# A change to a kernel

A Trainium2 kernel in raw Bass. Each change is traced through the code before it is run; then its result is given, and at the end why.

## The inputs

From the reference program:

~~~python
kernel_name = 'mk_hybrid_d2_jaxref_r8_0c78fb'
~~~

The reference program's inputs, by name, type and shape:

~~~text
L0_attn_a_x: float32 [4, 512, 128]
L0_attn_a_Wq: float32 [4, 128, 128]
L0_attn_a_Wk: float32 [4, 128, 128]
L0_attn_a_Wv: float32 [4, 128, 128]
L0_attn_a_Wo: float32 [4, 128, 128]
L0_attn_a_bo: float32 [4, 128]
L0_attn_a_ln1_g: float32 [4, 128]
L0_attn_a_ln1_b: float32 [4, 128]
L0_attn_a_W1: float32 [4, 128, 512]
L0_attn_a_b1: float32 [4, 512]
L0_attn_a_W2: float32 [4, 512, 128]
L0_attn_a_b2: float32 [4, 128]
L0_attn_a_ln2_g: float32 [4, 128]
L0_attn_a_ln2_b: float32 [4, 128]
L0_attn_b_w_attn: float32 [128, 384]
L0_attn_b_w_proj: float32 [128, 128]
L0_attn_b_embk: float32 [128, 8]
L0_attn_b_embv: float32 [128, 8]
L0_ffn_Wg: float32 [128, 8]
L0_ffn_bg: float32 [8]
L0_ffn_We: float32 [8, 128, 128]
L0_ffn_be: float32 [8, 128]
L1_attn_a_Wq: float32 [128, 128]
L1_attn_a_bq: float32 [128]
L1_attn_a_Wk: float32 [128, 128]
L1_attn_a_bk: float32 [128]
L1_attn_a_Wv: float32 [128, 128]
L1_attn_a_bv: float32 [128]
L1_attn_a_Wo: float32 [128, 128]
L1_attn_a_bo: float32 [128]
L1_attn_a_rel_k_emb: float32 [257, 8]
L1_attn_a_rel_v_emb: float32 [257, 8]
L1_attn_b_Wq: float32 [128, 128]
L1_attn_b_bq: float32 [128]
L1_attn_b_Wk: float32 [128, 128]
L1_attn_b_bk: float32 [128]
L1_attn_b_Wv: float32 [128, 128]
L1_attn_b_bv: float32 [128]
L1_attn_b_k_kernel: float32 [128, 256]
L1_attn_b_k_D: float32 [128]
L1_attn_b_ssm_kernel: float32 [128, 256]
L1_attn_b_D: float32 [128]
L1_attn_b_Wo: float32 [128, 128]
L1_attn_b_bo: float32 [128]
L1_ffn_wqkv: float32 [2, 128, 1536]
L1_ffn_q_scale: float32 [2, 64]
L1_ffn_k_scale: float32 [2, 64]
L1_ffn_wo: float32 [2, 512, 128]
L1_ffn_ln_g: float32 [2, 128]
L1_ffn_ln_b: float32 [2, 128]
L1_ffn_w1: float32 [2, 128, 682]
L1_ffn_b1: float32 [2, 682]
L1_ffn_w2: float32 [2, 341, 128]
L1_ffn_b2: float32 [2, 128]
~~~

## The kernel

This version passes the check below. Parts that the changes do not touch are left out, as marked.

~~~python
from contextlib import ExitStack
import concourse.bass as bass
from concourse import mybir
F32 = mybir.dt.float32
F32R = mybir.dt.float32r
ALU = mybir.AluOpType
ACT = mybir.ActivationFunctionType
AX = mybir.AxisListType
P = 128
C = 4
T = 512
NT = T // P
BANKS = 8
NEG = -1.0e30
EPS = 1e-5
DEPTH_A, DH_A, LOC, BUCKET = 4, 16, 4, 64
NB_A = T // BUCKET
HID_A = 4 * P
HEADS_R, D_R, QG = 16, 8, 8
GROUPS = T // QG
TILES = C * GROUPS
# ... lines 22 to 30 stand in the diff
DEPTH_W, HEADS_W, D_W, WIN = 2, 8, 64, 64
PAIRS = HEADS_W // 2
HID_W, HT_W = 341, 3
TAPS, DFT = 256, 384
FT = DFT // P
def columns(parts):
    at, out = 0, {}
    for name, width in parts:
        out[name] = (at, width)
        at += width
    return out, at
CONST, CONST_W = columns([
    ("ident", 128), ("mean", 128), ("ones", 128), ("pair_ones", 128), ("own_query", 128), ("fold", 128),
# ... lines 44 to 50 left out
WE, WE_W = columns([("experts", EXPERTS * P), ("gate", EXPERTS), ("be", P), ("bg", EXPERTS)])
WR, WR_W = columns([("q", 128), ("k", 128), ("v", 128), ("o", 128), ("bq", 1), ("bk", 1), ("bv", 1), ("bo", 1)])
# ... lines 53 to 58 left out
SLOT = max(WA_W, WE_W, WR_W, WW_W, WH_W)
LOADS = ["A0", "A1", "A2", "A3", "E", "R0", "E", "R1", "W0", "W1", "H", "W0", "W1"]
class Step:
    def __init__(self, kind, n, k, load, stream, norm, updated, shift, affine, rotations, c=0, w=0, i=0, half=0, which=0, conv=0,
                 x="", pt=0, hp=0, src="", via="", dst="", gain=None, table=None, name="", u=0, tile=None):
        self.kind, self.n, self.k = kind, n, k
        self.load, self.stream, self.norm, self.shift = load, stream, norm, shift
# ... lines 66 to 68 left out
        self.half, self.which, self.conv = half, which, conv
        self.x, self.pt, self.hp = x, pt, hp
        self.src, self.via, self.dst = src, via, dst
# ... lines 72 to 110 left out
def make_plan():
    plan, seen, released = [], {}, []
    banks, before, newest = [], [], [-1] * BANKS
    state = {"tile": 0, "stream": 0, "load": -1, "pool": range(BANKS)}
    lane_norm, lane_shift, lane_stream = [-1] * C, [-1] * C, [0] * C
    def add(kind, load=None, **more):
        n = seen.get(kind, 0)
        seen[kind] = n + 1
        lane = more.get("c", 0)
# ... lines 120 to 123 left out
        step = Step(kind, n, state["tile"], load=state["load"] if load is None else load, stream=state["stream"],
                    norm=lane_norm[lane], updated=tuple(lane_stream),
                    shift=lane_shift[lane], affine=seen.get("affine", 0),
# ... lines 127 to 143 left out
    def weights():
# ... lines 145 to 210 left out
        norm(src="outer", via="stream", dst="normed", gain=None, table=None)
# ... lines 212 to 222 left out
        norm(src="outer", via="stream", dst="normed", gain=None, table=None)
# ... lines 224 to 228 left out
    def stage_w():
# ... lines 230 to 235 left out
        for layer in range(DEPTH_W):
# ... lines 237 to 239 left out
            slot, newest_in = [], {}
# ... lines 241 to 265 left out
            for j in range(len(units) + 4):
                c, at = divmod(j, lane_units)
# ... lines 268 to 278 left out
                if 2 <= j <= len(units) + 1:
                    lane, i, hp = units[j - 2]
                    add("w_turn", c=lane, i=i, hp=hp)
                if 3 <= j <= len(units) + 2:
                    lane, i, hp = units[j - 3]
# ... lines 284 to 321 left out
        norm(src="outer", via="stream", dst="normed", gain=None, table=None)
# ... lines 323 to 335 left out
    norm(src="outer", via="stream", dst="inner", gain=None, table=None)
# ... lines 337 to 341 left out
    norm(src="outer", via="stream", dst="inner", gain=None, table=None)
    stage_w()
    stage_h()
    norm(src="outer", via="stream", dst="inner", gain=None, table=None)
# ... lines 346 to 351 left out
        self.which, self.G, self.g = which, G, G % BATCH
        self.at = which * TILES + G
        self.batch = G // BATCH
        self.lane, self.block = divmod(self.batch, NT)
        self.group = BATCH * self.block + self.g
        self.nk = NT if which else self.block + 1
        self.slot = G // QG % 3
        self.cols = slice(QG * (G % QG), QG * (G % QG + 1))
# ... lines 360 to 362 left out
def hybrid_network(nc, ins, scratch, out):
    plan, released, bank_of, tile_before = make_plan()
    ctx = ExitStack()
    with ctx:
        def sb(name, shape, dtype=F32):
            return ctx.enter_context(nc.sbuf_tensor(name, shape, dtype))
        sems = {}
        def sem(name):
            if name not in sems:
                sems[name] = ctx.enter_context(nc.semaphore(name))
            return sems[name]
        bank = [ctx.enter_context(nc.psum_tensor(f"bank{b}", [P, T], F32)) for b in range(BANKS)]
# ... lines 375 to 382 left out
        slots = [sb(f"slot{s}", [P, SLOT]) for s in range(2)]
# ... lines 384 to 394 left out
        def carve(*shape):
            size = 1
            for s in shape:
                size *= s
            a = place[0][:, cursor[0]:cursor[0] + size]
            cursor[0] += size
            assert cursor[0] <= place[1], cursor[0]
            if len(shape) == 1:
                return a
            names = "abcd"[:len(shape)]
            return a.rearrange(f"p ({' '.join(names)}) -> p {' '.join(names)}",
                               **{n: s for n, s in zip(names[1:], shape[1:])})
# ... lines 407 to 413 left out
        TA = carve(2, 2, T)
# ... lines 415 to 427 left out
        rank = carve(16, 8)
        GS = carve(16, 8)
        GST = carve(C * T)
        ACC = carve(2, NT, P)
        cursor[0] = 0
# ... lines 433 to 439 stand in the diff
        cursor[0], place = 0, [halves, WORK_W - LOW]
        A4, AX4 = carve(2, 2, T), carve(2, 2, T)
        B4 = carve(2, T)
        EK_HI, EK_LO = carve(ET_W), carve(ET_W)
        place = [work, WORK_W]
        position_heads = shifted
        key_table = work[:, LOW + 2048:LOW + 2048 + ET_W]
        ET8 = work[0:D_R, LOW + 2048 + ET_W:LOW + 2048 + ET_W + 2 * T]
# ... lines 448 to 453 stand in the diff
        VW = carve(2, NT, T)
        R1, RS, R2 = carve(3, T), carve(3, T), carve(3, T)
        SW, PW = carve(2, 2, 256), carve(3, 2, 256)
        TW = carve(2, T)
        AW = carve(PAIRS, T)
# ... lines 459 to 475 left out
        def k_(name):
            a, w = CONST[name]
            return const[:, a:a + w]
        ident = k_("ident")
        eps_col = k_("eps")
        def wt(step, table_, name, lo=0, width=None):
            a, w = table_[name]
            s = slots[step.load % 2]
            return s[:, a + lo:a + lo + (w if width is None else width)]
        def bc(ap, shape):
            return ap.broadcast_to(shape)
# ... lines 487 to 491 left out
        def tile_of(k):
            return bank[bank_of[k]]
        block = ctx.enter_context(nc.Block())
        def source_ready(eng, s, c):
            if s.via == "shift":
                eng.wait_ge(sem("shift_done"), C * s.shift + c + 1)
            elif s.via == "norm":
                eng.wait_ge(sem("norm_done"), C * (s.norm - (s.kind == "norm_mean")) + c + 1)
            else:
                eng.wait_ge(sem("stream_done"), s.updated[c])
        def reached(eng, name, count):
# ... lines 503 to 511 stand in the diff
                yield T_, st
        def batch_after(T_, lag):
            k, rest = divmod(T_ - lag, BATCH)
            return k if rest == 0 and 0 <= k < BATCHES else None
        def folds_before(which, T_):
            return sum(lag + BATCH * k < T_ for lag in FOLDS[which] for k in range(BATCHES))
        def weights_here(eng, s):
            eng.wait_ge(sem(f"slot{s.load % 2}_loaded"), 16 * (s.load // 2 + 1))
        @block.sync
        def _(sp):
            stage_ends = {}
            for s in plan:
                if s.load >= 0 and s.kind not in ("weights", "tables"):
                    stage_ends[s.load] = s.stream + (s.kind in ("fold", "a_mlp", "expert_out", "r_out", "w_mlp", "h_out"))
            def tables(s):
                if s.which < 2:
                    w = s.which
                    if w == 1:
                        sp.wait_ge(sem("r_head_copied"), BATCHES)
# ... lines 531 to 533 left out
                    sp.dma_start(ET8[0:D_R, lo:lo + rows], ins["embk"][w]).then_inc(sem("embk_loaded"), 16)
# ... lines 535 to 537 left out
                    sp.dma_start(padded[0:first, :], bc(embv[0:1, :], [first, D_R])).then_inc(sem("embv_padded"), 16)
                    sp.dma_start(padded[first:first + rows, :], embv).then_inc(sem("embv_padded"), 16)
                    last = 2 * T - 1 - first - rows
                    sp.dma_start(padded[first + rows:2 * T - 1, :], bc(embv[rows - 1:rows, :], [last, D_R]))\
                        .then_inc(sem("embv_padded"), 16)
                    sp.wait_ge(sem("embk_widened"), 2 * w + 2)
                    for j in range(2 * QG):
                        shift = QG - 1 - j % QG
                        sp.dma_start(key_table[D_R * j:D_R * j + D_R, :], ET8[0:D_R, shift:shift + ET_W])\
                            .then_inc(sem("key_table"), 16)
                    sp.wait_ge(sem("embv_padded"), 48 * (w + 1))
                    sp.dma_start(value_table, bass.AP(padded.tensor, EV_LO * D_R, [[D_R, P], [1, EV_W * D_R]]))\
                        .then_inc(sem("value_table"), 16)
                    sp.dma_start(far_before, bass.AP(padded.tensor, 0, [[0, P], [1, QG * D_R]]))\
                        .then_inc(sem("value_table"), 16)
                    sp.dma_start(far_after, bass.AP(padded.tensor, (2 * T - 1 - QG) * D_R, [[0, P], [1, QG * D_R]]))\
                        .then_inc(sem("value_table"), 16)
                else:
                    sp.wait_ge(sem("r_head_copied"), 2 * BATCHES)
                    sp.dma_start(table[:, 6144:8192], ins["rotary"]).then_inc(sem("rotary_loaded"), 16)
                    sp.dma_start(table[:, 0:6144], ins["dft"]).then_inc(sem("dft_loaded"), 16)
            def weights(s):
                if s.load >= 2:
                    sp.wait_ge(sem("stream_done"), stage_ends[s.load - 2])
                src = ins["w" + s.name]
                sp.dma_start(slots[s.load % 2][:, 0:src.shape[1]], src).then_inc(sem(f"slot{s.load % 2}_loaded"), 16)
            def w_rotate(s):
                sp.wait_ge(sem("w_sin"), s.n + 1)
                step = D_W // 2
                for a in range(0, P, step):
                    to = a ^ step
                    sp.dma_start(R2[to:to + step, s.n % 3, :], RS[a:a + step, s.n % 3, :]).then_inc(sem(f"w_swapped{s.n % 3}"), 16)
# ... lines 570 to 588 left out
        def _(pe):
# ... lines 590 to 594 left out
            def mm(o, l, r, start=True, stop=True):
                return pe.matmul(o, l, r, start=start, stop=stop)
# ... lines 597 to 608 left out
            def norm_mean(s):
                source_ready(pe, s, s.c)
                mm(take(s.k)[:, :], k_("mean"), streams[s.src][:, s.c, :]).then_inc(tile_full, 1)
            def norm_scale(s):
                pe.wait_ge(sem("norm_squared"), s.n + 1)
                mm(take(s.k)[:, :], k_("mean"), squared[:, s.c, :]).then_inc(tile_full, 1)
# ... lines 615 to 625 left out
            def a_context(s):
# ... lines 627 to 634 left out
                for u in range(1, NB_A):
                    dst = o[0:64, (u - 1) * 65:u * 65]
# ... lines 637 to 694 left out
            def gate(s):
                o = take(s.k)
                for c in range(C):
                    pe.wait_ge(sem("norm_done"), C * s.norm + c + 1)
                    for a in range(NT):
                        dst = o[:, (c * NT + a) * 8:(c * NT + a + 1) * 8]
                        mm(dst, normed[:, c, a * P:(a + 1) * P], wt(s, WE, "gate"), stop=False)
                        last = mm(dst, k_("ones")[0:1, :], wt(s, WE, "bg")[0:1, :], start=False)
                last.then_inc(tile_full, 1)
            def gate_turn(s):
                pe.wait_ge(sem("gate_done"), s.n + 1)
                for c in range(C):
                    o = take(s.k + c)
                    for a in range(NT):
                        last = pe.transpose(o[0:8, a * P:(a + 1) * P], GS[:, c * NT + a, :], ident)
# ... lines 710 to 715 left out
            def expert_out(s):
# ... lines 717 to 720 left out
                for a in range(NT):
                    last = mm(o[:, a * P:(a + 1) * P], ACC[:, s.c % 2, a, :], ident, start=False, stop=(a == NT - 1))
# ... lines 723 to 732 left out
            def core(s):
                for k in s.tile:
                    name, count = released[k]
                    pe.wait_ge(sem(name), count)
                pe.wait_ge(sem("r_q_copied"), C * (s.which + 1))
                pe.wait_ge(sem("r_keys_split"), C * (s.which + 1))
                pe.wait_ge(sem("r_values_copied"), C * (s.which + 1))
# ... lines 740 to 745 stand in the diff
                    if t.g % 4 == 0:
                        Q = t.at // 4
# ... lines 748 to 754 stand in the diff
                            last = mm(bank[6][:, :], exact_("repeat")[:, to:to + P], rows_[:, half, Q % 2, :],
                                      start=(half == 0), stop=(half == 1))
                        last.then_inc(sem("r_repeated"), 1)
                def scores(t):
                    Q, o = t.at // 4, bank[t.G % 2]
                    reached(pe, "r_exp", t.at - 1)
                    mine = slice((t.g % 4) * P, (t.g % 4 + 1) * P)
                    for half, keys_ in ((0, KR_HI), (0, KR_LO), (1, KR_HI)):
                        mm(o[:, 0:t.nk * P], A4[:, half, Q % 2, mine], keys_[:, t.lane, 0:t.nk * P],
                           start=(half == 0 and keys_ is KR_HI), stop=False)
                    pe.wait_ge(sem("r_diagonal"), Q + 1)
                    at_table = (T - QG) - t.group * QG
                    for half in range(2):
                        last = mm(o[:, 0:t.nk * P], B4[:, Q % 2, mine], two_tables[half][:, at_table:at_table + t.nk * P],
                                  start=False, stop=(half == 1 and s.which == 1))
                    if s.which == 0:
                        last = mm(o[:, (t.nk - 1) * P:t.nk * P], exact_("causal_query"),
                                  exact_("causal_rows")[:, P - QG - QG * t.g:2 * P - QG - QG * t.g], start=False)
                    last.then_inc(sem("r_scores"), 1)
                def turn(t):
# ... lines 775 to 789 stand in the diff
                        elif apart > 1:
                            rows_ = far_after
# ... lines 792 to 800 stand in the diff
                    if not (0 <= k < BATCHES and part < QG):
                        return
                    lane, block = divmod(k, NT)
                    nk = NT if s.which else block + 1
                    two = sorted((2 * k % 3, (2 * k + 1) % 3))
                    moving = PT[:, two[0]:two[1] + 1:two[1] - two[0]]
                    steps = [(b, i) for b in range(nk) for i in range(4)]
                    if part == 0:
                        pe.wait_ge(sem("r_values_spread"), 4 * (C * s.which + lane) + 4)
                        reached(pe, "r_head_copied", BATCHES * s.which + k)
                    for b, i in steps[-(-part * len(steps) // QG):-(-(part + 1) * len(steps) // QG)]:
                        for strip in range(4):
                            last = mm(bank[7][32 * strip:32 * strip + 32, 0:P], VS[:, b, strip, i, :], moving[:, :, b, 4 * strip + i, :],
                                      start=((b, i) == steps[0]), stop=((b, i) == steps[-1]))
                        if (b, i) == steps[-1]:
                            last.then_inc(sem("r_values"), 1)
                def fold(T_):
                    for half, lag in enumerate(FOLDS[s.which]):
                        k = batch_after(T_, lag)
                        if k is None:
                            continue
                        pe.wait_ge(sem("r_chosen"), base + BATCH * k + QG * (half + 1))
                        if s.which == 0:
                            at_half = halves_of(k)[half]
                            for i in range(4):
                                for strip in range(4):
                                    last = mm(bank[7][32 * strip:32 * strip + 32, at_half:at_half + 64],
# ... lines 828 to 851 stand in the diff
                if s.which:
                    last = mm(o, wt(s, WR, "o"), position_heads[:, s.c, :], start=False)
                last.then_inc(tile_full, 1)
            def w_rotate(s):
                pe.wait_ge(sem("shift_done"), C * s.shift + s.c + 1)
                mm(take(s.k)[:, :], wt(s, WW, s.x, s.pt * P, P), shifted[:, s.c, :]).then_inc(tile_full, 1)
            def w_length(s):
                pe.wait_ge(sem("w_squared"), s.n + 1)
                mm(take(s.k)[:, :], k_("pair_ones"), SQW[:, s.which, :]).then_inc(tile_full, 1)
            def w_value(s):
                mm(take(s.k)[:, :], shifted[:, s.c, s.i * P:(s.i + 1) * P], wt(s, WW, "v")).then_inc(tile_full, 1)
            def w_scores(s):
                pe.wait_ge(sem("w_scaled"), 8 * (s.n // 16) + 2 * s.hp + 2)
                lo = 0 if s.i else WIN
                for a in range(2):
                    rows_ = slice(D_W * a, D_W * a + D_W)
                    mm(take(s.k + a)[:, WIN + lo:256], QW[rows_, s.hp, s.i * P:(s.i + 1) * P],
                       KW[rows_, s.hp, s.i * P - WIN + lo:(s.i + 1) * P]).then_inc(tile_full, 1)
            def w_turn(s):
                pe.wait_ge(sem("w_weighed"), s.n + 1)
                o = take(s.k)
                for a in range(2):
                    for blk in range(0 if s.i else 1, 2):
                        last = pe.transpose(o[:, (2 * a + blk) * P:(2 * a + blk + 1) * P],
                                            PW[:, s.n % 3, a, blk * P:(blk + 1) * P], ident)
# ... lines 877 to 939 left out
            def h_forward(s):
# ... lines 941 to 959 left out
            parts = dict(weights=lambda s: weights_here(pe, s), enter=enter, leave=leave, norm_mean=norm_mean, norm_scale=norm_scale, a_project=a_project, a_context=a_context,
                         a_scores=a_scores, a_turn=a_turn, a_values=a_values, a_out=a_out, a_mlp=a_mlp, gate=gate, gate_turn=gate_turn,
                         expert=expert, expert_out=expert_out, r_project=r_project, core=core, r_out=r_out,
                         w_rotate=w_rotate, w_length=w_length, w_value=w_value, w_scores=w_scores, w_turn=w_turn,
# ... lines 964 to 970 left out
        def _(act):
# ... lines 972 to 979 left out
            def norm_scale(s):
                variance = full(s.k)[:, :]
                act.activation(variance, variance, ACT.Ln, bias=eps_col[:, 0:1]).then_inc(sem("norm_log"), 1)
                act.wait_ge(sem("norm_log"), s.n + 1)
                act.activation(squared[:, s.c, :], variance, ACT.Exp, scale=-0.5).then_inc(sem("norm_rstd"), 1)
            def a_project(s):
# ... lines 986 to 993 left out
                act.activation(EE[:, :, :], EB[:, :, :], ACT.Exp).then_inc(sem("a_linear_exp"), 1)
            def a_context(s):
                copy(QT[0:64, :], full(s.k)[0:64, :]).then_inc(sem("a_q_turned"), 1)
            def a_scores(s):
                i, lo = s.i % 2, (0 if s.w else P)
                for h in range(LOC):
                    act.wait_ge(sem("a_scored"), LOC * s.n + h + 1)
                    last = act.activation(PA[:, i, h, lo:256], SA[:, i, h, lo:256], ACT.Exp, scale=-1.0,
                                          bias=small_a[:, s.i % 4, h:h + 1], accum_out=small_a[:, 4 + s.i % 4, h:h + 1])
                last.then_inc(sem("a_exp"), 1)
            def a_turn(s):
                i = s.i % 2
                src, dst = full(s.k), TA[:, i, 0, :]
                if s.w:
                    copy(dst, src[:, :]).then_inc(sem("a_turned_act"), 1)
                else:
                    copy(dst.rearrange("p (a b t) -> p a b t", a=2, b=2)[:, :, 1, :],
                         src[:, :].rearrange("p (a b t) -> p a b t", a=2, b=2)[:, :, 1, :]).then_inc(sem("a_turned_act"), 1)
            def a_out(s):
                copy(AT, full(s.k)[:, :]).then_inc(sem("a_heads"), 1)
            def a_mlp(s):
                for j in range(4):
                    act.activation(HB[:, s.c, j, :], full(s.k + j)[:, :], ACT.Gelu, bias=wt(s, WA, "b1", j, 1))\
                        .then_inc(sem("a_gelu"), 1)
                act.preload_act_table_set("natural_log_exp_and_others")
            def gate(s):
                act.wait_ge(sem("gate_shifted"), s.n + 1)
                act.activation(GE, GL, ACT.Exp).then_inc(sem("gate_exp"), 1)
# ... lines 1022 to 1024 left out
            def r_project(s):
                act.wait_ge(tile_full, s.k + 2)
                keys_ = KR_HI[:, s.c, :]
                if s.which == 0:
                    act.activation(keys_, tile_of(s.k + 1)[:, :], ACT.Identity, scale=float(D_R) ** -0.5)\
                        .then_inc(sem("r_keys_copied"), 1)
                else:
                    act.activation(keys_, tile_of(s.k + 1)[:, :], ACT.Identity, bias=wt(s, WR, "bk"))\
# ... lines 1033 to 1035 left out
            def core(s):
                def turned(t):
                    act.wait_ge(sem("r_turned"), t.at + 1)
                    m = t.G // QG
                    if t.G % QG == 0 and m >= 3:
                        act.wait_ge(sem("r_values"), BATCHES * s.which + (m - 3) // 2 + 1)
                    copy(PT[:, t.slot, 0:t.nk, :, t.cols].rearrange("p b h q -> p b q h"),
                         bank[2 + t.G % 2][:, 0:t.nk * P].rearrange("p (b q h) -> p b q h", b=t.nk, q=QG))\
                        .then_inc(sem("r_turn_copied"), 1)
# ... lines 1045 to 1055 stand in the diff
                full(s.k)
                act.activation(SQW[:, s.which, :], tile_of(s.k)[:, :], ACT.Square).then_inc(sem("w_squared"), 1)
            def w_length(s):
                act.wait_ge(tile_full, s.k + 1)
                act.activation(tile_of(s.k)[:, :], tile_of(s.k)[:, :], ACT.Ln, bias=eps_col[:, 1:2], scale=2.0 ** 30)\
                    .then_inc(sem("w_log"), 1)
                act.wait_ge(sem("w_log"), s.n + 1)
                reached(act, "w_scaled", s.n - s.i + 1)
                act.activation(RNW[:, s.which, :], tile_of(s.k)[:, :], ACT.Exp, bias=eps_col[:, 2:3], scale=-0.5)\
# ... lines 1065 to 1067 left out
            def w_scores(s):
                lo = 64 if s.i else P
                for a in range(2):
                    act.wait_ge(sem("w_scored"), 2 * s.n + a + 1)
                    last = act.activation(PW[:, s.n % 3, a, lo:256], SW[:, s.n % 2, a, lo:256], ACT.Exp, scale=-1.0,
                                          bias=small_w[:, s.n % 4, a:a + 1], accum_out=small_w[:, s.n % 4, 2 + a:3 + a])
# ... lines 1074 to 1086 left out
            def w_mlp(s):
                for j in range(HT_W):
                    act.activation(GW[:, s.n % 2, j, :], full(s.k + 2 * j)[:, :], ACT.Gelu, bias=wt(s, WW, "b1g", j, 1))\
# ... lines 1090 to 1097 left out
            def h_project(s):
                act.activation(KH[:, s.c, :], full(s.k)[:, :], ACT.Identity, bias=wt(s, WH, "bk")).then_inc(sem("h_projected"), 1)
                act.activation(VH[:, s.c, :], full(s.k + 1)[:, :], ACT.Identity, bias=wt(s, WH, "bv")).then_inc(sem("h_projected"), 1)
                act.activation(QH[:, s.c, :], full(s.k + 2)[:, :], ACT.Identity, bias=wt(s, WH, "bq")).then_inc(sem("h_projected"), 1)
            def h_turn(s):
                copy(KTH[:, s.n % 2, :, :].rearrange("p a t -> p (a t)"), full(s.k)[:, :]).then_inc(sem("h_turned"), 1)
            def h_forward(s):
                for part in range(2):
                    copy(XH[:, s.n % 2, part, :], full(s.k + part)[:, 0:DFT]).then_inc(sem("h_transformed"), 1)
            parts = dict(weights=lambda s: weights_here(act, s), norm_mean=norm_mean, norm_scale=norm_scale, a_project=a_project, a_context=a_context, a_scores=a_scores, a_turn=a_turn,
# ... lines 1108 to 1116 left out
        def _(dve):
# ... lines 1118 to 1125 left out
            def tables(s):
# ... lines 1127 to 1132 left out
                dve.tensor_copy(ET8[:, 0:lo], bc(ET8[:, lo:lo + 1], [D_R, lo])).then_inc(sem("embk_widened"), 1)
# ... lines 1134 to 1141 left out
            def add_residual(s, k, stream, bias=None):
                o = full(k)[:, :]
                if bias is None:
                    step = dve.tensor_tensor(stream[:, s.c, :], o, stream[:, s.c, :], ALU.add)
                else:
                    step = dve.scalar_tensor_tensor(out=stream[:, s.c, :], in0=o, scalar=bias, in1=stream[:, s.c, :],
                                                    op0=ALU.add, op1=ALU.add)
                step.then_inc(sem("stream_done"), 1)
            def fold(s):
# ... lines 1151 to 1157 left out
            def norm_scale(s):
                dst = streams[s.dst][:, s.c, :]
# ... lines 1160 to 1164 left out
                else:
                    dve.tensor_tensor(dst, centered[:, s.c, :], squared[:, s.c, :], ALU.mult).then_inc(sem("norm_done"), 1)
# ... lines 1167 to 1228 left out
            def gate(s):
                v = "p (t e) -> p t e"
                wide = [P, 16, EXPERTS]
                dve.tensor_copy(GG, full(s.k)[:, 0:P].rearrange(v, t=16)).then_inc(sem("gate_copied"), 1)
                dve.wait_ge(sem("gate_copied"), s.n + 1)
                link(dve.tensor_reduce(out=gmax, in_=GG, axis=AX.X, op=ALU.max))
                dve.tensor_tensor(GL, GG, bc(gmax.unsqueeze(2), wide), ALU.subtract).then_inc(sem("gate_shifted"), 1)
                dve.memset(GST, 0.0)
                dve.wait_ge(sem("gate_exp"), s.n + 1)
                link(dve.tensor_reduce(out=gsum, in_=GE, axis=AX.X, op=ALU.add))
                link(dve.reciprocal(gsum, gsum))
                link(dve.tensor_tensor(GG, GE, bc(gsum.unsqueeze(2), wide), ALU.mult))
                square = [P, 16, EXPERTS, EXPERTS]
                other, own = bc(GG.unsqueeze(2), square), bc(GG.unsqueeze(3), square)
                v4 = "p t (e o) -> p t e o"
                dve.tensor_tensor(CMP.rearrange(v4, e=8), other, own, ALU.is_gt)
                link(dve.tensor_tensor(CEQ.rearrange(v4, e=8), other, own, ALU.is_equal))
                link(dve.tensor_tensor(CEQ, CEQ, bc(k_("lower").unsqueeze(1), [P, 16, 64]), ALU.mult))
                link(dve.tensor_tensor(CMP, CMP, CEQ, ALU.add))
                link(dve.tensor_reduce(out=rank, in_=CMP.rearrange(v4, e=8), axis=AX.X, op=ALU.add))
                link(dve.scalar_tensor_tensor(out=GL, in0=rank, scalar=2.0, in1=GG, op0=ALU.is_lt, op1=ALU.mult))
                link(dve.tensor_reduce(out=gsum2, in_=GL, axis=AX.X, op=ALU.add))
                link(dve.reciprocal(gsum2, gsum2))
                dve.tensor_tensor(GS, GL, bc(gsum2.unsqueeze(2), wide), ALU.mult).then_inc(sem("gate_done"), 1)
            def expert(s):
                if s.half == 0 and s.c == 0:
                    dve.wait_ge(sem("gate_done"), s.n // (2 * C) + 1)
                for e in range(EXPERTS):
                    for a in range(2):
# ... lines 1258 to 1261 left out
                        if e == 0:
                            step = dve.tensor_scalar(acc, o, share, None, ALU.mult)
                        else:
                            dve.wait_ge(sem("expert_scaled"), 16 * s.n + 2 * (e - 1) + a + 1)
                            step = dve.scalar_tensor_tensor(out=acc, in0=o, scalar=share, in1=acc, op0=ALU.mult, op1=ALU.add)
                        step.then_inc(sem("expert_scaled"), 1)
            def expert_out(s):
                add_residual(s, s.k, outer)
            def r_project(s):
# ... lines 1271 to 1273 left out
                if s.c == 0:
                    dve.wait_ge(sem("key_table"), 16 * 2 * QG * (s.which + 1))
                    dve.tensor_copy(EK_HI, key_table).then_inc(sem("r_key_halves"), 1)
                    dve.wait_ge(sem("r_key_halves"), 2 * s.which + 1)
                    dve.tensor_tensor(EK_LO, key_table, whole_words(EK_HI), ALU.subtract).then_inc(sem("r_key_halves"), 1)
# ... lines 1279 to 1282 left out
                else:
                    link(dve.tensor_scalar(whole, o, wt(s, WR, "bq"), float(D_R) ** -0.5, ALU.add, ALU.mult))
                link(dve.tensor_copy(QR_HI[:, s.c, :].bitcast(F32R), whole))
                dve.tensor_tensor(QR_LO[:, s.c, :], whole, QR_HI[:, s.c, :], ALU.subtract).then_inc(sem("r_q_copied"), 1)
                dve.wait_ge(sem("r_keys_copied"), C * s.which + s.c + 1)
                scalar, op = (float(D_R) ** -0.5, ALU.mult) if s.which == 0 else (wt(s, WR, "bk"), ALU.add)
                dve.scalar_tensor_tensor(out=KR_LO[:, s.c, :], in0=tile_of(s.k + 1)[:, :], scalar=scalar,
                                         in1=whole_words(KR_HI[:, s.c, :]), op0=op, op1=ALU.subtract).then_inc(sem("r_keys_split"), 1)
# ... lines 1291 to 1297 stand in the diff
                def chosen(t):
                    half = t.G // QG % 2
                    dve.wait_ge(sem("r_embedded"), t.at + 1)
                    if t.G % QG == 0:
                        reached(dve, "r_folded", 2 * BATCHES * s.which + 2 * (t.batch - 1) + half + 1 if t.batch else 0)
                    dve.tensor_tensor(WB[:, half, :, t.cols], bank[4 + t.G % 2][:, 0:P].rearrange("p (h q) -> p h q", h=HEADS_R),
                                      k_("own_query").rearrange("p (h q) -> p h q", h=HEADS_R), ALU.mult)\
                        .then_inc(sem("r_chosen"), 1)
                def diagonal(t):
                    if t.g % 4 == 0:
                        Q = t.at // 4
                        dve.wait_ge(sem("r_repeated"), Q + 1)
                        dve.tensor_tensor(B4[:, Q % 2, :].rearrange("p (a f) -> p a f", a=4),
                                          bank[6][:, :].rearrange("p (a f) -> p a f", a=4),
                                          bc(k_("diag_query").unsqueeze(1), [P, 4, P]), ALU.mult)\
                            .then_inc(sem("r_diagonal"), 1)
                def maxima(t):
                    dve.wait_ge(sem("r_scores"), t.at + 1)
                    dve.tensor_reduce(out=NBR[:, t.G % 4:t.G % 4 + 1], in_=bank[t.G % 2][:, 0:score_columns(t)], axis=AX.X, op=ALU.max,
# ... lines 1317 to 1330 stand in the diff
                        return
                    dve.wait_ge(sem("r_values"), BATCHES * s.which + k + 1)
                    if s.which == 0:
                        dve.wait_ge(sem("r_folded"), 2 * k + 2)
                    lane, block = divmod(k, NT)
                    places = [(0, 0, P)] if halves_of(k)[0] == 0 else [(0, 64, 64), (64, 0, 64)]
                    for to, src, n in places:
                        dst, o = centered[:, lane, block * P + to:block * P + to + n], bank[7][:, src:src + n]
                        if s.which == 0:
                            last = dve.tensor_copy(dst, o)
                        else:
# ... lines 1342 to 1353 stand in the diff
                t = 0 if s.x == "q" else 2
                if s.n == 0:
                    dve.wait_ge(sem("rotary_loaded"), 16)
                reached(dve, "w_scaled", s.n - 2)
                dve.wait_ge(sem("w_squared"), s.n + 1)
# ... lines 1359 to 1367 left out
            def w_scores(s):
                lo = 64 if s.i else P
                for a in range(2):
                    dve.tensor_tensor_reduce(out=SW[:, s.n % 2, a, lo:256], in0=full(s.k + a)[:, lo:256],
                                             in1=k_("window_mask")[:, lo - 64:192], scale=-8.0, scalar=3e38,
# ... lines 1373 to 1384 left out
            def w_weigh(s):
# ... lines 1386 to 1389 left out
                for a in range(2):
                    row = PW[:, s.n % 3, a, lo:256]
                    last = dve.tensor_scalar(row, row, inverse[:, a:a + 1], None, ALU.mult)
# ... lines 1393 to 1402 left out
            def h_forward(s):
# ... lines 1404 to 1420 left out
            parts = dict(weights=lambda s: weights_here(dve, s), tables=tables, enter=enter, leave=leave, norm_mean=norm_mean, norm_scale=norm_scale, fold=fold, a_project=a_project,
                         a_linear=a_linear, a_context=a_context, a_scores=a_scores, a_turn=a_turn, a_values=a_values,
                         a_out=a_out, a_mlp=a_mlp, gate=gate, expert=expert, expert_out=expert_out, r_project=r_project,
                         core=core, r_out=r_out, w_rotate=w_rotate, w_scale=w_scale, w_scores=w_scores, w_turn=w_turn,
                         w_weigh=w_weigh, w_out=w_out, w_mlp=w_mlp, h_forward=h_forward, h_inverse=h_inverse, h_out=h_out)
            dve.wait_ge(sem("const_loaded"), 16)
            for s in plan:
                if s.kind in parts:
                    parts[s.kind](s)
        @block.gpsimd
        def _(pool):
            half = P // 2
            def norm_scale(s):
                if s.gain:
# ... lines 1435 to 1438 left out
                    a = streams[s.dst][:, s.c, :]
                    pool.tensor_scalar(a, a, wt(s, s.table, s.gain[1]), None, ALU.add).then_inc(sem("norm_done"), 1)
                    pool.wait_ge(sem("norm_done"), C * s.norm + s.c + 1)
            def shift(s):
                reached(pool, "w_added", s.rotations)
# ... lines 1444 to 1447 left out
                if s.c == 0 and s.via == "norm":
                    for lane in range(C):
                        source_ready(pool, s, lane)
                    stage = s.n // (2 * DEPTH_W * C)
                    pool.memset(PW[:, :, :, 0:WIN], 0.0).then_inc(sem("pad_cleared"), 1)
                    pool.wait_ge(sem("pad_cleared"), stage + 1)
# ... lines 1454 to 1459 stand in the diff
                pool.memset(VS, 0.0).then_inc(sem("r_values_cleared"), 1)
                pool.wait_ge(sem("r_values_cleared"), s.which + 1)
                def spread(t):
                    Q, half, first = t.at // 4, t.g % 2, t.group - t.g % 4
                    queries = (QR_HI, QR_LO)[half]
                    if t.g % 4 == 2 and t.G >= 8:
                        pool.wait_ge(sem("r_scores"), t.at - t.G % 4 - 4)
                    if t.g % 4 >= 2:
                        one_lane = queries[:, t.lane, first * QG:(first + 4) * QG]
                        pool.tensor_tensor(A4[:, half, Q % 2, :].rearrange("p (t h) -> p t h", h=HEADS_R),
                                           bc(one_lane.unsqueeze(2), [P, 4 * QG, HEADS_R]),
                                           bc(k_("spread_mask").unsqueeze(1), [P, 4 * QG, HEADS_R]), ALU.mult)\
                            .then_inc(sem("r_spread" if s.which == 0 else "r_keys_spread"), 1)
                    elif s.which:
                        if Q >= CHUNKS + 2:
                            pool.wait_ge(sem("r_repeated"), Q - 1)
                        by_token = queries[:, :, first * QG:(first + 4) * QG].rearrange("p l t -> p t l")
                        mask = k_("swap_mask")[:, HEADS_R * t.lane:HEADS_R * (t.lane + 1)].rearrange("p (l m) -> p l m", l=C)
                        wide = [P, 4 * QG, C, HEADS_R // C]
                        pool.tensor_tensor(AX4[:, half, Q % 2, :].rearrange("p (t l m) -> p t l m", t=4 * QG, l=C),
                                           bc(by_token.unsqueeze(3), wide), bc(mask.unsqueeze(1), wide), ALU.mult)\
                            .then_inc(sem("r_spread"), 1)
                def lane_values(T_):
                    lane, rest = divmod(T_ - (BATCH + 2), NT * BATCH)
                    if T_ == 0:
                        lane, rest = 0, 0
                    elif rest or not 1 <= lane < C:
                        return
# ... lines 1488 to 1499 stand in the diff
                pool.tensor_tensor(R1[:, s.n % 3, :], R1[:, s.n % 3, :], R2[:, s.n % 3, :], ALU.add).then_inc(sem("w_added"), 1)
            def h_forward(s):
                b = s.n % 2
# ... lines 1503 to 1509 stand in the diff
                    parts[s.kind](s)
def shape_constants():
    import numpy as np
    p = np.arange(P)
    const = np.zeros((P, CONST_W), np.float32)
    def put(name, a):
        at, w = CONST[name]
        const[:a.shape[0], at:at + w] = a
    put("ident", np.eye(P))
# ... lines 1519 to 1521 left out
    put("own_query", QG - 1 - p[:, None] % 64 // D_R == p[None, :] % QG)
    put("fold", (p[None, :] // 32 == p[None, :] % 32 // D_R) & (p[:, None] % D_R == p[None, :] % D_R))
    put("spread_mask", p[:, None] // D_R == np.arange(HEADS_R)[None, :])
    x = np.arange(192)[None, :]
    put("repeat", (p[:, None] % D_R == x % D_R) & (x // 64 == 1))
    put("diag_query", p[:, None] % 64 // D_R == p[None, :] // HEADS_R)
    put("causal_query", p[:, None] == p[None, :] // HEADS_R)
    x = np.arange(2 * P - QG)[None, :]
    put("causal_rows", np.where((x - (P - QG) > p[:, None]) & (p[:, None] < QG), NEG, 0.0))
    lane_head = np.arange(C)[:, None] + 4 * (np.arange(HEADS_R)[None, :] % 4)
    put("swap_mask", p[:, None] // D_R == lane_head.reshape(1, -1))
# ... lines 1533 to 1551 left out
    turn = np.arange(T)[:, None] * theta[None, :]
# ... lines 1553 to 1557 left out
def lay_out(inputs):
    import numpy as np
    arrays = {}
    def pack(name, names, width, parts):
        a = np.zeros((P, width), np.float32)
        for key, value in parts.items():
            at, w = names[key]
# ... lines 1565 to 1631 left out
~~~

## The check

Each version is built for the chip and then run in the instruction-level simulator with its race detector on. The run must end, and the outputs must be finite and agree with the reference within bounds. A version can fail by a data race, a semaphore race, a deadlock, NaN or inf, wrong values, a read of memory that it has not written, or a refusal by the build. The simulator fills memory that was never written with NaN and refuses most reads of bytes that still belong to an earlier tile.

## Change 1, to the kernel above

~~~diff
--- before.py
+++ after.py
@@ -22,9 +22,10 @@
 CHUNKS = TILES // 4
 BATCH = 16
 BATCHES = TILES // BATCH
-SCORES, NORMAL, TURN, EMBED, CHOSEN = 6, 7, 8, 9, 10
+SCORES, TURN, EMBED, CHOSEN = 6, 8, 10, 12
 FOLDS, VALUES = ((24, 26), (18, 26)), 24
 STEPS = TILES + BATCH + 2
+assert STEPS % 2 == 0
 ET_W = 2 * T - QG
 EV_LO, EV_W = 2 * P, 3 * P
 EXPERTS = 8
@@ -433,7 +434,7 @@
         place = [low, LOW]
         QR_HI, QR_LO = squared, inner
         VR = normed[:, :, :].rearrange("p c (a f) -> p c a f", a=NT)
-        PR = carve(3, T)
+        PR3 = carve(3, T)
         NBR, RSR, RIR = carve(4), carve(8), carve(8)
         VS = carve(NT, 4, 4, 32)
         PT = carve(3, NT, HEADS_R, QG * QG)
@@ -448,6 +449,7 @@
         value_table = table_low[:, 0:EV_W * D_R]
         far_before, far_after = table_low[:, EV_W * D_R:EV_W * D_R + 64], table_low[:, EV_W * D_R + 64:EV_W * D_R + 128]
         KR_HI, KR_LO = (table_keys[:, a * C * T:(a + 1) * C * T].rearrange("p (c t) -> p c t", c=C) for a in range(2))
+        PR = [PR3[:, 0], PR3[:, 1], PR3[:, 2], slots[1][:, WR_W + 2048:WR_W + 2048 + T]]
         WB = slots[1][:, WR_W:WR_W + 2 * HEADS_R * QG * QG].rearrange("p (a h q) -> p a h q", a=2, h=HEADS_R)
         cursor[0] = 0
         QW, KW = carve(PAIRS, T), carve(PAIRS, T)
@@ -503,9 +505,9 @@
             if not isinstance(count, int) or count > 0:
                 eng.wait_ge(sem(name), count)
         def score_columns(t):
-            return t.nk * P if t.which or t.g < 3 else (t.nk - 1) * P + (t.g + 1) * QG
+            return t.nk * P if t.which or t.g < 4 else (t.nk - 1) * P + (t.g + 1) * QG
         def core_steps(which):
-            for T_ in range(STEPS):
+            for T_ in range(0, STEPS, 2):
                 def st(work_, lag, T_=T_):
                     if 0 <= T_ - lag < TILES:
                         work_(Tile(which, T_ - lag))
@@ -740,6 +742,7 @@
                 pe.wait_ge(sem("r_key_halves"), 2 * (s.which + 1))
                 pe.wait_ge(sem("r_constants"), 1)
                 pe.wait_ge(sem("value_table"), 48 * (s.which + 1))
+                pe.wait_ge(sem("value_table_relative"), 1)
                 two_tables = (EK_HI, EK_LO)
                 base = s.which * TILES
                 def spread(t):
@@ -748,7 +751,7 @@
                         pe.wait_ge(sem("r_spread"), 2 * Q + 2)
                         if s.which:
                             pe.wait_ge(sem("r_keys_spread"), 2 * (Q - CHUNKS) + 2)
-                            reached(pe, "r_position_copied", folds_before(1, t.G + SCORES - 1))
+                            reached(pe, "r_position_copied", 4 * folds_before(1, t.G + SCORES - 2))
                         rows_ = A4 if s.which == 0 else AX4
                         for half in range(2):
                             to = QG * D_R * (1 - half)
@@ -775,15 +778,16 @@
                     pe.wait_ge(sem("r_normal"), t.at + 1)
                     o = bank[2 + t.G % 2]
                     for b in range(t.nk):
-                        last = pe.transpose(o[:, b * P:(b + 1) * P], PR[:, t.G % 3, b * P:(b + 1) * P], ident)
+                        last = pe.transpose(o[:, b * P:(b + 1) * P], PR[t.G % 4][:, b * P:(b + 1) * P], ident)
                     last.then_inc(sem("r_turned"), 1)
                 def embedded(t):
                     pe.wait_ge(sem("r_turn_copied"), t.at + 1)
                     reached(pe, "r_chosen", t.at - 1)
                     o = bank[4 + t.G % 2]
-                    for b in range(max(t.nk, 2)):
+                    near = list(range(t.nk)) if s.which else [t.block - 1, t.block]
+                    for j, b in enumerate(near):
                         apart = b - t.block
-                        if b >= t.nk:
+                        if b < 0:
                             rows_ = k_("zeros")
                         elif apart < -1:
                             rows_ = far_before
@@ -792,9 +796,8 @@
                         else:
                             first = (P * (apart + 1) + P - QG - QG * t.g) * D_R
                             rows_ = value_table[:, first:first + QG * D_R]
-                        strip = slice(64 * (b % 2), 64 * (b % 2) + 64)
-                        last = mm(o[strip, 0:P], rows_, PT[:, t.slot, min(b, t.nk - 1), :, t.cols],
-                                  start=(b < 2), stop=(b + 2 >= max(t.nk, 2)))
+                        strip = slice(64 * (j % 2), 64 * (j % 2) + 64)
+                        last = mm(o[strip, 0:P], rows_, PT[:, t.slot, max(b, 0), :, t.cols], start=(j < 2), stop=(j + 2 >= len(near)))
                     last.then_inc(sem("r_embedded"), 1)
                 def values(T_):
                     k, part = divmod(T_ - VALUES, BATCH)
@@ -828,24 +831,27 @@
                                               k_("fold")[:, 32 * i:32 * i + 32], WB[:, half, 4 * strip + i, :],
                                               start=False, stop=False)
                         else:
-                            pe.wait_ge(sem("r_diagonal"), min(CHUNKS * 2, CHUNKS + (T_ - SCORES) // 4 + 1))
-                            reached(pe, "r_position_copied", folds_before(s.which, T_))
-                            rows_ = slice(32 * (k // NT), 32 * (k // NT) + 32)
-                            for to in range(C):
-                                for i in range(4):
-                                    last = mm(bank[6][rows_, 64 * to:64 * to + 64], k_("fold")[:, 32 * i:32 * i + 32],
+                            pe.wait_ge(sem("r_diagonal"), min(CHUNKS * 2, CHUNKS + (T_ - 4) // 4 + 1))
+                            reached(pe, "r_position_copied", 4 * folds_before(s.which, T_))
+                            for i in range(4):
+                                for to in range(C):
+                                    last = mm(bank[6][32 * to:32 * to + 32, 0:64], k_("fold")[:, 32 * i:32 * i + 32],
                                               WB[:, half, C * i + to, :], start=(i == 0), stop=(i == 3))
                         last.then_inc(sem("r_folded"), 1)
                 for T_, st in core_steps(s.which):
                     st(scores, SCORES)
-                    st(spread, SCORES - 1)
+                    st(scores, SCORES - 1)
+                    st(spread, SCORES - 2)
                     st(turn, TURN)
+                    st(turn, TURN - 1)
                     st(embedded, EMBED)
+                    st(embedded, EMBED - 1)
                     values(T_)
+                    values(T_ + 1)
                     fold(T_)
                 pe.wait_ge(sem("r_head_copied"), BATCHES * (s.which + 1))
                 if s.which:
-                    pe.wait_ge(sem("r_position_copied"), 2 * BATCHES)
+                    pe.wait_ge(sem("r_position_copied"), 2 * C * BATCHES)
             def r_out(s):
                 o = take(s.k)[:, :]
                 last = mm(o, wt(s, WR, "o"), centered[:, s.c, :], stop=not s.which)
@@ -1045,11 +1051,13 @@
                 def exps(t):
                     act.wait_ge(sem("r_max"), t.at + 1)
                     n = score_columns(t)
-                    act.activation(PR[:, t.G % 3, 0:n], bank[t.G % 2][:, 0:n], ACT.Exp, bias=NBR[:, t.G % 4:t.G % 4 + 1],
+                    act.activation(PR[t.G % 4][:, 0:n], bank[t.G % 2][:, 0:n], ACT.Exp, bias=NBR[:, t.G % 4:t.G % 4 + 1],
                                    accum_out=RSR[:, t.G % 8:t.G % 8 + 1]).then_inc(sem("r_exp"), 1)
                 for T_, st in core_steps(s.which):
                     st(exps, SCORES)
+                    st(exps, SCORES - 1)
                     st(turned, TURN)
+                    st(turned, TURN - 1)
             def w_rotate(s):
                 if s.c == 0 and s.pt == 0 and s.x == "q":
                     act.wait_ge(sem("norm_done"), C * (s.norm + 1))
@@ -1291,7 +1299,7 @@
             def core(s):
                 def normal(t):
                     inverse = RIR[:, t.G % 8:t.G % 8 + 1]
-                    row = PR[:, t.G % 3, 0:score_columns(t)]
+                    row = PR[t.G % 4][:, 0:score_columns(t)]
                     dve.wait_ge(sem("r_exp"), t.at + 1)
                     link(dve.reciprocal(inverse, RSR[:, t.G % 8:t.G % 8 + 1]))
                     dve.tensor_scalar(row, row, inverse, None, ALU.mult).then_inc(sem("r_normal"), 1)
@@ -1317,14 +1325,15 @@
                                       negate=True).then_inc(sem("r_max"), 1)
                 def position_copy(T_):
                     for half, lag in enumerate(FOLDS[s.which]):
-                        k = batch_after(T_, lag + 1)
+                        k = batch_after(T_, lag + 2)
                         if s.which == 0 or k is None:
                             continue
                         dve.wait_ge(sem("r_folded"), 2 * BATCHES + folds_before(s.which, T_))
                         lane, block = divmod(k, NT)
-                        rows_, to = slice(32 * lane, 32 * lane + 32), block * P + 64 * half
-                        dve.tensor_copy(position_heads[rows_, :, to:to + 64],
-                                        bank[6][rows_, 0:256].rearrange("p (l q) -> p l q", l=C)).then_inc(sem("r_position_copied"), 1)
+                        to = block * P + 64 * half
+                        for one in range(C):
+                            dve.tensor_copy(position_heads[32 * lane:32 * lane + 32, one, to:to + 64],
+                                            bank[6][32 * one:32 * one + 32, 0:64]).then_inc(sem("r_position_copied"), 1)
                 def head_copy(T_):
                     k = batch_after(T_, VALUES + QG)
                     if k is None:
@@ -1342,12 +1351,15 @@
                             last = dve.tensor_scalar(dst, o, wt(s, WR, "bv"), None, ALU.add)
                     last.then_inc(sem("r_head_copied"), 1)
                 for T_, st in core_steps(s.which):
-                    st(normal, NORMAL)
                     st(chosen, CHOSEN)
+                    st(chosen, CHOSEN - 1)
                     position_copy(T_)
                     head_copy(T_)
-                    st(diagonal, SCORES - 1)
                     st(maxima, SCORES)
+                    st(maxima, SCORES - 1)
+                    st(normal, SCORES)
+                    st(diagonal, SCORES - 2)
+                    st(normal, SCORES - 1)
             def r_out(s):
                 add_residual(s, s.k, outer, wt(s, WR, "bo") if s.which else None)
             def w_rotate(s):
@@ -1454,6 +1466,12 @@
                 pool.tensor_copy(shifted[0:half, s.c, :], inner[0:half, s.c, :])
                 pool.tensor_copy(shifted[half:P, s.c, 1:T], inner[half:P, s.c, 0:T - 1]).then_inc(sem("shift_done"), 1)
                 pool.wait_ge(sem("shift_done"), s.n + 1)
+            def gate(s):
+                if s.n == 0:
+                    pool.wait_ge(sem("value_table"), 48)
+                    rows_ = value_table.rearrange("p (x d) -> p x d", d=D_R)
+                    pool.tensor_tensor(rows_, rows_, bc(far_before[:, 0:D_R].unsqueeze(1), [P, EV_W, D_R]), ALU.subtract)\
+                        .then_inc(sem("value_table_relative"), 1)
             def core(s):
                 pool.wait_ge(sem("r_q_copied"), C * (s.which + 1))
                 pool.wait_ge(sem("r_values_copied"), C * (s.which + 1))
@@ -1488,12 +1506,17 @@
                     if lane:
                         pool.wait_ge(sem("r_values"), BATCHES * s.which + NT * lane)
                     for i in range(4):
-                        pool.tensor_copy(VS[:, :, :, i, D_R * i:D_R * i + D_R].rearrange("p b s d -> p (b s) d"),
-                                         VR[:, lane].rearrange("p b (s x) -> p (b s) x", s=4)[:, :, D_R * i:D_R * i + D_R])\
-                            .then_inc(sem("r_values_spread"), 1)
+                        dst = VS[:, :, :, i, D_R * i:D_R * i + D_R].rearrange("p b s d -> p (b s) d")
+                        src = VR[:, lane].rearrange("p b (s x) -> p (b s) x", s=4)[:, :, D_R * i:D_R * i + D_R]
+                        if s.which:
+                            step = pool.tensor_copy(dst, src)
+                        else:
+                            step = pool.tensor_tensor(dst, src, bc(far_before[:, 0:D_R].unsqueeze(1), [P, 4 * NT, D_R]), ALU.add)
+                        step.then_inc(sem("r_values_spread"), 1)
                 for T_, st in core_steps(s.which):
                     lane_values(T_)
                     st(spread, 0)
+                    st(spread, -1)
             def w_rotate(s):
                 pool.wait_ge(sem("w_cos"), s.n + 1)
                 pool.wait_ge(sem(f"w_swapped{s.n % 3}"), 64 * (s.n // 3 + 1))
@@ -1503,7 +1526,7 @@
                 pool.wait_ge(sem("h_multiplied"), s.n + 1)
                 pool.tensor_tensor(YH[:, b, 0, :], M1[:, b, 0, :], M2[:, b, 1, :], ALU.subtract).then_inc(sem("h_product"), 1)
                 pool.tensor_tensor(YH[:, b, 1, :], M1[:, b, 1, :], M2[:, b, 0, :], ALU.add).then_inc(sem("h_product"), 1)
-            parts = dict(weights=lambda s: weights_here(pool, s), norm_scale=norm_scale, shift=shift, core=core, w_rotate=w_rotate, h_forward=h_forward)
+            parts = dict(weights=lambda s: weights_here(pool, s), norm_scale=norm_scale, shift=shift, gate=gate, core=core, w_rotate=w_rotate, h_forward=h_forward)
             pool.wait_ge(sem("const_loaded"), 16)
             for s in plan:
                 if s.kind in parts:
~~~

### Trace

1. The diff, in order.
- Constants: lags become SCORES 6, TURN 8, EMBED 10, CHOSEN 12; NORMAL goes; STEPS must be even.
- PR becomes four buffers, three carved and one in `slots[1]` behind WB.
- `score_columns` threshold moves from 3 to 4; `core_steps` advances by 2.
- PE core: a wait on `value_table_relative`, spread waits on 4x `r_position_copied`, turn uses `PR[t.G % 4]`, embedded visits only blocks block-1 and block when which is 0, the fold for which 1 puts each `to` in its own quadrant of bank 6, and the loop handles tile pairs.
- ACT core: the paired loop, `PR[t.G % 4]`.
- DVE core: normal's row, position_copy at lag+2 with four copies, a reordered paired loop.
- Pool: a new gate part subtracts far_before from value_table; VS adds far_before when which is 0; spread is paired.

2. Sizes. TILES = 4*64 = 256, STEPS = 256+16+2 = 274, so the assert holds and T_ runs 0, 2, ..., 272. Tile T_-lag is even for an even lag and odd for an odd one, and each stage has one of each, so every tile is visited once.

3. Does the fourth PR buffer overlap anything? WB takes 2*16*64 = 2048 words from WR_W = 516, and PR[3] starts at 2564 and ends at 3076. R0 is load 5 and R1 load 7, both in slot 1; the E load between goes to slot 0. W1 is load 9, waiting for `stage_ends[7]`. SLOT includes WW_W, whose parts are left out, so the size cannot be formed in full; w_rotate and w_value alone show q, k and v of 512 words each. Nothing printed contradicts the fit.

4. Are columns of PR read that were not written? With four buffers, g = 0..3 of a batch write nk*P columns into each of the four, the masked ones exp to 0. Later g write (g+1)*8 columns of the last block and leave those zeros. BATCH 16 is a multiple of 4, so each batch refreshes all four.

5. Is PR[G%4] overwritten before its transpose? exps(t) waits r_max(t), hence scores(t). For t = 10, scores run at T_ = 16; turn(6) ran at T_ = 14. TensorE matmuls complete in program order (the Trainium skill, tensor engine page), so scores(10) complete implies turn(6) complete. Closed.

6. The relative table. Normalised rows sum to 1, so adding far_before to every value and subtracting it from the near table leaves the result equal; blocks older than block-1 need nothing, and b = -1 uses zeros with the written `PT[..., 0, ...]`. Pool waits `value_table` 48 before subtracting, PE waits `value_table_relative` 1. The which 1 reload follows `r_head_copied` 16, and which 1 uses the plain table and plain VS. The broadcast shapes agree: [P,384,8] and [P,16,8]. The place of the tables step in the plan is left out; the printed waits of `tables` for which 0 name no pool semaphore.

7. Which 1 fold. Each quadrant `32*to` holds one accumulation group with start at i = 0, so no `first_mm` clears another group's bits. Fold at T_ = 18 waits r_diagonal 64+14//4+1 = 68; the chunk of tile 12 was repeated at T_ = 16, so four chunks are done and the number is right. Spread at T_ = 20 waits 4*1 copies; position_copy for lag 18 is at DVE T_ = 20 behind chosen(8) and chosen(9), whose embedded ran at PE T_ = 18. No cycle there.

8. Score and embed banks. scores(t) has `reached(pe, "r_exp", t.at - 1)`, so exps(t-2) is done before bank[G%2] is rewritten. embedded(t) has `reached(pe, "r_chosen", t.at - 1)`, so chosen(t-2) has left bank[4+G%2]. At T_ = 20 embedded(10) needs chosen(8), at DVE T_ = 20, which needs embedded(8) at PE T_ = 18. Both banks carry their own guard.

9. What guards bank[2+G%2] in turn? The complete waits of turn are `pe.wait_ge(sem("r_normal"), t.at + 1)`. The reader is ACT's turned, which copies `bank[2 + t.G % 2]` and increments r_turn_copied. Only embedded waits on that: `pe.wait_ge(sem("r_turn_copied"), t.at + 1)`.
Before the change turn had lag 8 and embedded lag 9, one tile a step. turn(T-8) followed embedded(T-10) of the previous step, which had waited for turned(T-10), the last reader of that bank. The guard came from PE's program order.
After the change the order in one step is turn(T-8), turn(T-7), embedded(T-10), embedded(T-9). The wait for turned(T-10) now stands behind turn(T-8).

10. First trip by hand. PE T_ = 8: scores(2), scores(3), spread(4), turn(0) to bank 2, turn(1) to bank 3; no embedded yet. PE T_ = 10: scores(4), scores(5), turn(2) to bank 2, turn(3) to bank 3, then embedded(0) with r_turn_copied >= 1. So turn(2) writes bank 2 before PE has waited for the copy of tile 0.

11. Does another chain order turned(0) before turn(2)? ACT at T_ = 8 runs exps(2), exps(3), turned(0), turned(1).
- turn(2) waits r_normal 3, normal(2), which waits r_exp 3, exps(2): before turned(0) on ACT.
- scores(4) waits r_exp 3 and scores(5) waits r_exp 4, exps(3): also before turned(0).
- The next ACT operation after turned(0) and turned(1) whose completion could prove them is exps(4), at ACT T_ = 10; it waits for maxima(4), and nothing before turn(2) on PE waits for it.
- scores(4)'s r_diagonal 2 comes from DVE diagonal(4), which waits only r_repeated. Pool spread waits r_scores. DVE chosen begins at T_ = 12.
No path exists.

12. A middle trip, T_ = 100: turn(92) to bank 2 needs the copy of tile 90. ACT at T_ = 98 runs exps(92), exps(93), turned(90). PE has waited for exps(93) through scores(95), then for normal(92); the wait for turned(90) is in embedded(90), later. The same hole recurs in every step, for bank 3 as well: turn(93) against turned(91).
PE writes and ScalarE reads of one bank and quadrant together raise a collision, which the Trainium skill's PSUM page says hardware does not arbitrate. The copy is also exposed to overwritten data.

13. PT, WB and bank 7 briefly. turned(24) waits r_values 1, finished at PE T_ = 30, and runs at ACT T_ = 32. chosen(16) at DVE T_ = 28 waits fold half 0, at T_ = 24 or 18. values(24) follows embedded(15), which waited copy 16. head_copy for k = 15 falls at T_ = 272, the last step. These hold.

14. Weighing. Deadlock, sizes and arithmetic show no fault in the printed lines. The transposes into banks 2 and 3 have lost the order against ScalarE's copy of two tiles earlier, from T_ = 10 of the first core on. A detector that goes by ordering should report it there; wrong values could only follow later. The forecast is a data race on a PSUM bank.

Verdict before the run: it fails with a data race (chance of passing: 6 in 100).

### Result

The version failed with a data race.

~~~text
PsumBankConflict: PSUM bank conflict (core 0): PE WRITE(bank2) and the earlier Activation READ(bank2) both use PSUM bank 2, partitions 0-31, and nothing orders them: the earlier instruction is Activation instruction #662 and engine PE is only synchronized with Activation instructions through #661.
Prior Instruction I-23809 : ACT Activation wait:S[r_turned]>=1 out=[dt.float32@low_set+3604:[[15912, 128], [1, 8], [64, 16]]] in=[dt.float32@bank2_set:[[512, 128], [1, 128]], 0, 1, 0] func=ActivationFunctionType.Identity  update:S[r_turn_copied]++1
Current Instruction I-4444 :  PE Matmult wait:S[r_normal]>=3 out=[dt.float32@bank2_set:[[512, 128], [1, 128]]] in=[dt.float32@const_set:[[2188, 128], [1, 128]], dt.float32@low_set+1024:[[15912, 128], [1, 128]]] start_tensor_calc=True stop_tensor_calc=True is_transpose=True tile_size=(128, 128) tile_position=(0, 0)  update:S[r_turned]++1
~~~

## Trying a fix

Steps 9 to 11 found it. The PE write waiting `r_normal` >= 3 is turn(2); the earlier Activation #662 read, waiting `r_turned` >= 1, is turned(0), both on bank 2. PE is synchronized only through #661. turn must itself wait until the copy of tile t-2 has completed.

~~~diff
--- before.py
+++ after.py
@@ -777,4 +777,5 @@
                 def turn(t):
                     pe.wait_ge(sem("r_normal"), t.at + 1)
+                    reached(pe, "r_turn_copied", t.at - 1)
                     o = bank[2 + t.G % 2]
                     for b in range(t.nk):
~~~

Count `t.at - 1` covers copies through tile t-2, for both banks and both cores; tiles 0 and 1 skip it. That copy stands in ACT's previous step. Even turned(24), needing `r_values` 1, follows values finished at PE T_ = 30, before turn(26) at T_ = 34, so no cycle appears. Score, embed, PT and bank 6 guards recount correctly. The remaining risk is a hidden fault in left-out placement of tables or `value_table`. Chance of passing: 86 in 100.

The patched version passed the check.

The run confirms that one wait in `turn` lets the version pass in the simulator; it was not run on a chip. The patch cures the fault for both banks, keeps the paired steps, and gives up only starting a transpose before the copy two tiles earlier ends. The cause's "turn must itself wait" is too strong: issuing both `embedded` calls ahead of both `turn` calls would also place `r_turn_copied` waits first. The try's clause that tiles 0 and 1 skip the wait is true of the first core only. In the second core their counts are 255 and 256, which the 256 copies of the first core already meet.

## Why change 1 failed

Accesses to one PSUM bank and quadrant by two engines must be ordered. The rule is the Trainium skill's PSUM page's: hardware does not arbitrate, a collision raises an error and readers mostly get wrong data. A chip run whose accesses overlap would be harmed (not run).

Before the change, the previous step's `embedded` held PE for the bank's last copy, so program order protected `turn`.

The trace in hindsight. Steps 9 to 11 decided it, and they hold: the guard stood in another stage, the pairing put it behind the write, and no other chain replaced it.

Step 2 is too broad in one clause: it says that each stage has one lag of each parity, but `st(spread, SCORES - 2)` on PE and `st(diagonal, SCORES - 2)` on DVE have lag 4 alone and visit only even tiles. That loses no work, since both act only where `t.g % 4 == 0`. The recounts of the fourth PR buffer at 2564 to 3076, `r_diagonal` 68 at T_ = 18, `turned(24)` at T_ = 32, and `head_copy` for k = 15 at T_ = 272 hold.

Step 3 rested on left-out column widths, and step 6 on the left-out place of the tables step. The patched version adds one wait in `turn` and leaves both as they were, so its pass settles both doubts for the simulator. The trace named no second fault, and the run showed none.

To carry over. When a software-pipelined loop is widened to two tiles a step, check for each double-buffered PSUM bank whether its overwrite was guarded only by a wait in another stage, and whether that wait still comes first on the writing engine.
